# A change to a kernel

A Trainium2 kernel in raw Bass. Each change is traced through the code before it is run; then its result is given, and at the end why.

## The inputs

From the reference program:

~~~python
kernel_name = 'mk_adj_ffn_d1_adj_r2_e1c5f3'
_drawn_inputs = setup_inputs
def setup_inputs(seed: int=0):
    np.random.seed(seed)
    _w = jnp.asarray
    def _rec_inputs():
        import jax
        import jax.numpy as jnp
        _gk = jax.random.key(seed)
        x = -0.0002928 + 1 * jax.random.normal(jax.random.fold_in(_gk, 1), (4096, 256), jnp.float32)
        _w = (1.0 + jnp.arange(4096, dtype=jnp.float32)) ** (-0.5)
        _w = _w / _w.mean()
        _pij = jnp.clip(0.000976562 * _w[:, None] * _w[None, :], 0.0, 1.0)
        _a = jax.random.uniform(jax.random.fold_in(_gk, 2), (4096, 4096)) < _pij
        _a = jnp.logical_or(_a, jnp.eye(4096, dtype=bool))
        _af = _a.astype(jnp.float32)
        _af = _af * jax.random.uniform(jax.random.fold_in(_gk, 3), (4096, 4096), jnp.float32, 0.05, 1)
        adj = _af
        return (x, adj)
    x, adj = _rec_inputs()
    def _L0_gnn_setup():
        import jax, jax.numpy as jnp
        import numpy as np
        N = 4096
        IN_C = 256
        OUT_C = 256
        key = jax.random.key(seed)
        k1, k2, k3 = jax.random.split(key, 3)
        x = jax.random.normal(k1, (N, IN_C), dtype=jnp.float32)
        adj = jax.random.uniform(k2, (N, N), dtype=jnp.float32)
        w = jax.random.uniform(k3, (IN_C, OUT_C), dtype=jnp.float32)
        return {'x': x, 'adj': adj, 'w': w}
    _L0_gnn_all = _L0_gnn_setup()
    _L0_gnn_in = {k: v for k, v in _L0_gnn_all.items() if k in ('w',)}
    del _L0_gnn_all
    def _L0_ffn_setup():
        import jax, jax.numpy as jnp
        import numpy as np
        B, S, H, E, K = (8, 2048, 256, 8, 2)
        key = jax.random.key(seed)
        ks = jax.random.split(key, 7)
        s_h = 1.0 / np.sqrt(H)
        s_2h = 1.0 / np.sqrt(2 * H)
        return {'x': jax.random.normal(ks[0], (B, S, H), dtype=jnp.float32), 'gate_w': jax.random.uniform(ks[1], (H, E), minval=-s_h, maxval=s_h, dtype=jnp.float32), 'gate_b': jax.random.uniform(ks[2], (E,), minval=-s_h, maxval=s_h, dtype=jnp.float32), 'w1': jax.random.uniform(ks[3], (E, H, 2 * H), minval=-s_h, maxval=s_h, dtype=jnp.float32), 'b1': jax.random.uniform(ks[4], (E, 2 * H), minval=-s_h, maxval=s_h, dtype=jnp.float32), 'w2': jax.random.uniform(ks[5], (E, 2 * H, H), minval=-s_2h, maxval=s_2h, dtype=jnp.float32), 'b2': jax.random.uniform(ks[6], (E, H), minval=-s_2h, maxval=s_2h, dtype=jnp.float32)}
    _L0_ffn_all = _L0_ffn_setup()
    _L0_ffn_in = {k: v for k, v in _L0_ffn_all.items() if k in ('gate_w', 'gate_b', 'w1', 'b1', 'w2', 'b2')}
    del _L0_ffn_all
    return {'x': x, 'adj': adj, 'L0_gnn_w': _L0_gnn_in['w'], 'L0_ffn_gate_w': _L0_ffn_in['gate_w'], 'L0_ffn_gate_b': _L0_ffn_in['gate_b'], 'L0_ffn_w1': _L0_ffn_in['w1'], 'L0_ffn_b1': _L0_ffn_in['b1'], 'L0_ffn_w2': _L0_ffn_in['w2'], 'L0_ffn_b2': _L0_ffn_in['b2']}
def setup_inputs(seed=0):
    import zlib
    import numpy as np
    out = dict(_drawn_inputs(seed))
    spreads = {}
    factors = {'L0_ffn_gate_b': 3.717, 'L0_ffn_b1': 8.0, 'L0_ffn_b2': 7.128}
    for name, (base, spread) in spreads.items():
        noise = np.random.default_rng([zlib.crc32(name.encode()), seed]).standard_normal(out[name].shape)
        drawn = base * np.exp(spread * noise) if base else spread * noise
        out[name] = jnp.asarray(drawn.astype(out[name].dtype))
    for name, factor in factors.items():
        out[name] = (out[name] * factor).astype(out[name].dtype)
    return out
~~~

## The kernel

This version passes the check below. Parts that the changes do not touch are left out, as marked.

~~~python
from contextlib import ExitStack
import concourse.bass as bass
from concourse import mybir
F32 = mybir.dt.float32
F32R = mybir.dt.float32r
BF16 = mybir.dt.bfloat16
I32 = mybir.dt.int32
U32 = mybir.dt.uint32
ALU = mybir.AluOpType
ACT = mybir.ActivationFunctionType
AX = mybir.AxisListType
P = 128
N = 4096
C = 256
KC = C // P
NT = N // P
BW = 512
SUB = BW // P
NB = N // BW
RING = 5
SPARE = 4
YT = 2
SLOT = SUB * BW
GUESS = float(0x5F3759DF)
NATURAL = [1, 2, 3, 4, 4, 4, 4, 4]
ORDER = [(0, 0), (1, 0), (2, 0), (3, 0), (1, 1), (2, 1), (3, 1), (0, 1), (2, 2), (3, 2), (0, 2), (1, 2),
# ... lines 27 to 31 left out
CUTS = [[{0}, {1, 2, 3}, {4, 5, 6, 7}], [{0, 1}, {2, 3}, {4, 5, 6, 7}], [{0, 1, 2}, {3, 4, 5, 6, 7}],
        [{0, 1, 2, 3}, {4, 5, 6, 7}], [{0, 1, 2, 3, 4}, {5, 6, 7}], [{0, 1, 2, 3, 4, 5}, {6, 7}],
        [{0, 1, 2, 3, 4, 5, 6}, {7}], [{0, 1, 2, 3, 4, 5, 6, 7}]]
PIECES_AT = [None, (1, 2, 2, 3, 3, 3), (4, 5, 6, 7, 7), (8, 9, 10, 11), (13, 14, 16, 18), (20, 21, 23, 24),
             (26, 28, 30, 32), (33, 34, 36, 37)]
SPARE_UNTIL = (4, 4, 6, 6)
TWO_HALVES = 42
EPS = 1e-5
E = 8
F = 512
KF = F // P
SLOTS = 2 * NT + E - 1
FAR = 3.0e38
CW = 2 * NT
NOTE = 2
PAGES = E * NT
MATRICES = [(0, 0, "both"), (0, 1, "both"), (0, 2, "both"), (0, 3, "both"), (0, 4, "both"), (0, 5, "both"),
            (0, 6, "both"), (0, 7, "both"), (1, 4, "both"), (1, 5, "both"), (1, 0, "both"), (1, 1, "both"),
            (1, 6, "both"), (1, 7, "both"), (1, 3, "both"), (1, 2, "both")]
STAGED = [0, 1, 2, 3, 4, 5, 0, 1, 2, 3, 4, 5, 0]
BETWEEN = [(41, 42, 43), (41, 43, 44), (45, 46, 47)]
RAWS = 2
TOGETHER = 8
LEAVES = (42, 45, 48, 50, 53, 56, 60)
ROUTES = [(7, 6), (5, 4), (1,), (0,), (3,), (2,)]
BY_POOL = (7, 8, 9, 10, 11)
AFTER = ((3, 4, 5, 6), (12, 13, 14, 15))
STAGES = 6
BIASES = 15
SLOT_HOTS = 7
WHOLE = float(2 ** 23)
NOTES = 3
READY = 41
WIDTHS = dict(ident=P, before=P, lane=P, tile=SLOTS, expert=E, step=NT, column=CW, row=1)
def const_slices():
    at, out = 0, {}
    for name, width in WIDTHS.items():
        out[name] = slice(at, at + width)
        at += width
    return out, at
class Chain:
    def __init__(self, eng, sem):
        self.eng, self.sem, self.n = eng, sem, 0
    def step(self, ins):
        self.n += 1
        ins.then_inc(self.sem, 1)
        self.eng.wait_ge(self.sem, self.n)
class Piece:
    def __init__(self, t, runs):
        self.t, self.runs = t, runs
        self.width = runs[0][2]
class Block:
    def __init__(self, i, j):
        self.i, self.j = i, j
        self.diagonal = i == j
        self.sums = j < NATURAL[i]
        self.first = self.closes = False
class Group:
    def __init__(self, i, blocks, whole, ends):
        self.i, self.blocks, self.whole, self.ends = i, blocks, whole, ends
class Unit:
    def __init__(self, u, tile, count):
        self.u, self.tile, self.count = u, tile, count
class Route:
    def __init__(self, u, tile, count, last):
        self.u, self.tile, self.count, self.last = u, tile, count, last
        self.at = 0
def pieces_of(t):
    at, width = NATURAL[t] * BW, N - NATURAL[t] * BW
    tiles = [t * SUB + r for r in range(SUB)]
    out = []
    while width >= SLOT // 2 + BW:
        big = min(SLOT, width)
        out += [Piece(t, [(n, at, big)]) for n in tiles]
        at, width = at + big, width - big
    if width:
        together = max(1, SLOT // width)
        out += [Piece(t, [(n, at, width) for n in tiles[k:k + together]]) for k in range(0, SUB, together)]
    return out
class Plan:
    def __init__(self):
# ... lines 113 to 127 left out
        for n, g in enumerate(self.groups):
            g.n = n
            g.blocks[0].first, g.blocks[-1].closes = True, True
        for g in sorted(groups, key=lambda g: g.blocks[0].n):
            halves = range(2 if g.blocks[-1].n >= TWO_HALVES else 3)
# ... lines 133 to 141 left out
        self.units = [Unit(u, g.i * SUB, SUB) for u, g in enumerate(self.ending[:-1])]
# ... lines 143 to 151 left out
    def scripted(self):
        end = self.mult[-1].n
        steps = range(-1, end + 1)
        evicts, inside, after = ({n: [] for n in steps} for _ in range(3))
        late = []
        for g in self.groups:
            if g is not self.ending[-1]:
                (evicts[g.blocks[-1].n + 2] if g.blocks[-1].n + 2 <= end else late).append(("evict", g))
        loads = {n: [] for n in steps}
        for b in self.mult:
# ... lines 162 to 171 left out
        for t in range(1, NB):
            for p, n in zip(self.pieces[t], PIECES_AT[t], strict=True):
                pieces[n].append(p)
        columns = {}
# ... lines 176 to 196 left out
        for n, steps_of in enumerate(BETWEEN):
            for kind, at in zip(("fetch", "high", "low"), steps_of, strict=True):
                (notes_at if kind == "fetch" else inside)[at].append((kind, n))
        first = list(self.pieces[0])
# ... lines 201 to 232 left out
    def numbered(self):
# ... lines 234 to 272 left out
        self.runs_by = [sum(len(p.runs) for ps_ in self.pieces[:t + 1] for p in ps_) for t in range(NB)]
        late = sorted(range(RING), key=lambda s: -free_at[holders[s]])
        place = {old: new for new, old in enumerate(late)}
        for kind, what in self.script:
            if kind in ("piece", "load") and what.slot < RING:
                what.slot = place[what.slot]
        self.holders = [holders[k] for k in late] + holders[RING:]
def graph_layer(nc, ctx, x, adj, adj_rows, w, gate_w, gate_b, b1, b2, const, rows, notes, sums, consts, at_const, acc,
                ids, dst, gates, tile_expert, due, raw, weights, spare, b1a, b2a):
    plan = Plan()
    units, routes, ending = plan.units, plan.routes, plan.ending
    end = plan.mult[-1]
    def sb(name, shape, dt=F32, ctx=ctx):
        return ctx.enter_context(nc.sbuf_tensor(name, shape, dt))
    def ps(name, shape):
        return ctx.enter_context(nc.psum_tensor(name, shape, F32))
    def sem(name):
        return ctx.enter_context(nc.semaphore(name))
    flat = "p t c -> p (t c)"
    w1r, w1l, w2r = weights.w1r, weights.w1l, weights.w2r
    zr = w1r.rearrange("p e k f -> p (e k f)").rearrange("p (t c) -> p t c", c=C)
# ... lines 294 to 344 left out
    w_raw, xht = sum_v[:, 1, :, 0:C], sum_v[:, 2, :, :]
    ident = consts[:, at_const["ident"]]
    def ring(k):
        return raw[:, k, :, :] if k < RING else spare[k - RING][:, :, :]
    def dinv(tile):
        return roots[:, tile // SUB, 0, tile % SUB:tile % SUB + 1]
    def both(tile):
        return roots[:, tile // SUB, 1, tile % SUB:tile % SUB + 1]
    kept = RING - (STAGES - 2) // 2
    zeros = eb[:, 0, :]
    room = xe[:, :, :, :].rearrange("p h t c -> p (h t c)")
    paged = room[:, 0:P * NOTE * PAGES // P].rearrange("p (c r) -> p c r", c=PAGES // P)
    owner = room[:, P * NOTE * PAGES // P:P * NOTE * PAGES // P + PAGES // P * SLOTS].rearrange("p (c q) -> p c q", q=SLOTS)
    room = room[:, P * NOTE * PAGES // P + PAGES // P * SLOTS:]
    hots_at = E * NT + 4 * E
    def lane_hot(n):
        if n < 8:
            return eb[:, n // 2, n % 2 * P:(n % 2 + 1) * P]
        return xh[:, n // 4 % 2, 2 + n // 2 % 2, n % 2 * P:(n % 2 + 1) * P]
    def slot_hot(n):
        at = hots_at + n % SLOT_HOTS * 2 * SLOTS
        return room[:, at:at + 2 * SLOTS].rearrange("p (d q) -> p d q", d=2)
    ps_prod = ps("ps_prod", [P, 2, SUB, C])
    ps_x = ps("ps_x", [P, 2, BW])
    ps_y = ps("ps_y", [P, 2, BW])
    halves = [ps_prod[:, 0], ps_prod[:, 1], ps_x.rearrange("p h (a c) -> p (h a) c", c=C)]
    xt_parts = [ps_x.rearrange("p h i -> p (h i)"), ps_prod[:, 1].rearrange(flat)]
    y_parts = [ps_y.rearrange("p h i -> p (h i)"), ps_prod[:, 0].rearrange(flat)]
    ps_gate = ps_y[:, 0, 0:NT * E].rearrange("p (t e) -> p t e", e=E)
    ps_deg = ps_y[:, 1, 0:NT]
    ps_rank = ps_y[:, 1, NT:NT + NT * E].rearrange("p (t e) -> p t e", e=E)
    ps_slots = ps_x[:, 0, 0:(NOTE + 2) * SLOTS].rearrange("p (k q) -> p k q", q=SLOTS)
    ps_new = ps_y[:, 1, NT + NT * E:NT + NT * E + E]
    const_loaded = sem("const_loaded")
    w_loaded = sem("w_loaded")
    gate_loaded = sem("gate_loaded")
    x_loaded = [sem(f"x_loaded{i}") for i in range(NB)]
    raw_loaded = [sem(f"raw_loaded{i}") for i in range(RING + SPARE)]
    ones_set = sem("ones_set")
    means_set = sem("means_set")
    w_mean = sem("w_mean")
    w_centred = sem("w_centred")
    w_high = sem("w_high")
    w_low = sem("w_low")
    v_step = sem("v_step")
    moments_ready = sem("moments_ready")
    xt_made = sem("xt_made")
    xt_high = sem("xt_high")
    xt_low = sem("xt_low")
    y_made = sem("y_made")
# ... lines 395 to 404 left out
    pair_done = sem("pair_done")
    acc_added = sem("acc_added")
    e_made = sem("e_made")
    relu_made = sem("relu_made")
# ... lines 409 to 420 left out
    owner_ready = sem("owner_ready")
    slots_made = sem("slots_made")
    hots_made = sem("hots_made")
    hots_used = sem("hots_used")
    x2_stored = [sem(f"x2_stored{i}") for i in range(2)]
    last_stored = [sem("last_rows_stored"), sem("last_x2_stored")]
    tables_set = sem("tables_set")
    number_set = sem("number_set")
    diff_ready = sem("diff_ready")
    exp_ready = sem("exp_ready")
    mask_ready = sem("mask_ready")
    guess_ready = sem("guess_ready")
    p_step = sem("p_step")
    rank_made = sem("rank_made")
    place_ready = sem("place_ready")
    note_ready = sem("note_ready")
    weights_loaded = [sem(f"weights_loaded{n}") for n in range(len(MATRICES))]
    weights_high = sem("weights_high")
    low_by_v = sem("low_by_v")
    low_by_p = sem("low_by_p")
    b_loaded = sem("b_loaded")
    x_strip = x.rearrange("(b t p) c -> b p t c", t=SUB, p=P)
    def of_unit(ap, unit):
        return ap[unit.tile * P:(unit.tile + unit.count) * P, :].rearrange("(t p) c -> p t c", p=P)
    def pairs_by(u):
        return sum(v.count for v in units[:u]) // YT
    def added_by(unit):
        return len(plan.groups) + unit.u - (len(units) - 2) if unit.count == YT else ending[unit.u].n + 1
    def sent_by(u):
        return 16 * 2 * sum(v.count for v in routes[u % NOTES:u:NOTES])
    def low_by(n):
        mine = [k for k in range(n + 1) if MATRICES[k][2] != "high" and (k in BY_POOL) == (n in BY_POOL)]
        return low_by_p if n in BY_POOL else low_by_v, len(mine)
    def stage_of(n):
        early = len(BETWEEN)
        if n < early:
            return sum_v[:, 0 if n >= RAWS else n], -1 if n < RAWS else n - 2 if n == RAWS else n - 1
        k = STAGED[n - early]
        where = ring_end[:, k] if k < STAGES - 2 else sum_v[:, k - STAGES + 2]
        before = [early + m for m in range(n - early) if STAGED[m] == k]
        return where, before[-1] if before else -1 if k < STAGES - 2 else early - 1
    def staged(n):
        where = stage_of(n)[0]
        return where if len(where.shape) == 2 else where.rearrange("p h i -> p (h i)")
    def let_go(eng, n):
        if MATRICES[n][2] == "high":
            eng.wait_ge(weights_high, n + 1)
        else:
            eng.wait_ge(*low_by(n))
    def fetch(eng, n):
        src = matrix(n)[0]
        eng.dma_start(staged(n).rearrange("p (k f) -> p k f", f=src.shape[1]), src.rearrange("(p k) f -> p k f", p=P)
                      ).then_inc(weights_loaded[n], 16)
    def rows_gone(eng, n):
        second, e, _ = MATRICES[n]
        for unit in units if second else ():
            if unit.tile // SUB == e:
                stored = (last_stored[1], 16 * 2) if unit in units[-2:] else (x2_stored[unit.u % 2], 16 * (unit.u // 2 + 1))
                eng.wait_ge(*stored)
                eng.wait_ge(xh_ready, unit.u + 1)
    def parts_free(e):
        return end.n if e // (E // 4) % 2 == 0 else end.n + 1
    def matrix(n):
        second, e, what = MATRICES[n]
        src = (weights.w2 if second else weights.w1)[e]
        parts_of = (weights.w2r, weights.w2l) if second else (weights.w1r, weights.w1l)
        high, low = (v[:, e].rearrange("p k f -> p (k f)") for v in parts_of)
        return src, passing[:, 1] if what == "low" else high, low
    block = ctx.enter_context(nc.Block())
    @block.sync
    def _(sp):
        def load_x(unit):
            if unit.u >= 2:
                sp.wait_ge(x2_ready, unit.u - 1)
            sp.dma_start(xe[:, unit.u % 2, 0:unit.count, :], of_unit(x, unit)).then_inc(xe_loaded[unit.u % 2], 16)
        def store(unit):
            sp.wait_ge(x2_ready, unit.u + 1)
            if unit.u >= 2:
                sp.wait_ge(x2_stored[unit.u % 2], 16 * (unit.u // 2))
            else:
                sp.wait_ge(cleared, 16 * (1 + PAGES // P))
            sp.dma_start(of_unit(sums, unit), acc[:, unit.tile:unit.tile + unit.count, :]
                         ).then_inc(x2_stored[unit.u % 2], 16)
            sp.wait_ge(xh_ready, unit.u + 1)
            sp.dma_start(of_unit(rows, unit), xh[:, unit.u % 2, 0:unit.count, :]
                         ).then_inc(rows_stored[unit.u % 2], 16)
        def free(slot_user):
            if isinstance(slot_user, Piece):
                sp.wait_ge(summed_a, slot_user.n_run)
            elif slot_user:
                sp.wait_ge(a_low, slot_user.n + 1)
                if slot_user.sums:
                    sp.wait_ge(summed_v, slot_user.n_sum)
        for kind, b in plan.script:
# ... lines 515 to 529 left out
            if kind == "z" and b == NB - 1:
                sp.dma_start(gw[:, :, :], gate_w.rearrange("(p k) e -> p k e", p=P)).then_inc(gate_loaded, 16)
                sp.dma_start(gb[:, 0, :], gate_b.partition_broadcast(P)).then_inc(gate_loaded, 16)
            if kind == "x_again":
                sp.wait_ge(z_low, NT)
# ... lines 535 to 537 left out
                if b.u + 2 < len(units):
                    load_x(units[b.u + 2])
                store(b)
            if kind == "fetch":
                if stage_of(b)[1] >= 0:
                    let_go(sp, stage_of(b)[1])
                else:
                    sp.wait_ge(deg_made, max(plan.columns_by))
                fetch(sp, b)
        for n in range(len(BETWEEN), len(MATRICES)):
            older = stage_of(n)[1]
            if older >= 0:
                let_go(sp, older)
            elif STAGED[n - len(BETWEEN)] >= STAGES - 2:
                sp.wait_ge(deg_made, max(plan.columns_by))
            elif STAGED[n - len(BETWEEN)] % 2 == 0:
                free(plan.holders[kept + STAGED[n - len(BETWEEN)] // 2])
            fetch(sp, n)
            if n == BIASES:
                for k in range(kept):
                    free(plan.holders[k])
                sp.dma_start(b1a[:, :, :], b1.rearrange("e f -> (e f)").partition_broadcast(P)).then_inc(b_loaded, 16)
                sp.dma_start(b2a[:, :, :], b2.rearrange("e f -> (e f)").partition_broadcast(P)).then_inc(b_loaded, 16)
        sp.wait_ge(b_loaded, 32)
        for q in range(2):
            sp.wait_ge(rows_stored[q], 16 * len(units[:-2][q::2]))
            sp.wait_ge(x2_stored[q], 16 * len(units[:-2][q::2]))
            sp.wait_ge(last_stored[q], 16 * 2)
    @block.gpsimd
    def _(pool):
        pool.memset(means[:, :], 1.0 / C).then_inc(means_set, 1)
        pool.memset(ones[:, :], 1.0).then_inc(ones_set, 1)
        pool.memset(ones_b[:, :], 1.0).then_inc(tables_set, 1)
        pool.wait_ge(const_loaded, 16)
        pool.tensor_copy(before_b[:, :], consts[:, at_const["before"]]).then_inc(tables_set, 1)
        lane, paged_by = consts[:, at_const["row"]], Chain(pool, p_step)
        paged_by.step(pool.tensor_scalar(page_of[:, 0:1], lane, float(NT), None, ALU.is_ge))
        for k in range(2, P // NT):
            paged_by.step(pool.tensor_scalar(page_of[:, 1:2], lane, float(NT * k), None, ALU.is_ge))
            paged_by.step(pool.tensor_tensor(page_of[:, 0:1], page_of[:, 0:1], page_of[:, 1:2], ALU.add))
        paged_by.step(pool.tensor_scalar(page_of[:, 1:2], page_of[:, 0:1], float(P // NT), None, ALU.add))
        paged_by.step(pool.tensor_scalar(page_at[:, :], page_of[:, 0:1], -float(NT), lane, ALU.mult, ALU.add))
        paged_by.step(pool.tensor_scalar(follows[:, :], page_at[:, :], 1.0, None, ALU.is_ge))
        for k in range(0, SLOTS + 1, 2):
            paged_by.step(pool.memset(before_it[:, max(k - 1, 0):min(k + 1, SLOTS)], 8.0 * k))
# ... lines 583 to 587 left out
        def send_notes(route, part):
            pool.wait_ge(place_ready, route.u + 1)
            pool.wait_ge(note_ready, route.u + 1)
            for n in range(part * SUB, (part + 1) * SUB):
                for k in range(2):
                    to = place[:, route.u % NOTES, k, n:n + 1].bitcast(U32)
                    pool.indirect_dma_start(notes, bass.IndirectOffsetOnAxis(ap=to, axis=0),
                                            note[:, route.u % NOTES, k, n, :], None).then_inc(notes_sent[route.u % NOTES], 16)
        def row_roots(unit):
            step = paged_by.step
            pool.wait_ge(guess_ready, unit.u + 1)
            a, r, tmp = (rp[:, k, 0:unit.count] for k in range(3))
            out = rstd[:, unit.u % 2, 0:unit.count]
            for n in range(3):
                step(pool.tensor_tensor(tmp, r, r, ALU.mult))
                step(pool.tensor_tensor(tmp, tmp, a, ALU.mult))
                step(pool.tensor_scalar(tmp, tmp, -0.5, 1.5, ALU.mult, ALU.add))
                step(pool.tensor_tensor(r if n < 2 else out, tmp, r, ALU.mult))
            step(pool.tensor_tensor(tmp, mv[:, unit.tile:unit.tile + unit.count, 0], out, ALU.mult))
            pool.tensor_scalar(shift[:, unit.u % 2, 0:unit.count], tmp, -1.0, None, ALU.mult).then_inc(shift_ready, 1)
        def low_part(n):
            _, high, low = matrix(n)
            pool.wait_ge(weights_high, n + 1)
            rows_gone(pool, n)
            pool.tensor_tensor(low, staged(n), high.bitcast(F32), ALU.subtract).then_inc(low_by_p, 1)
# ... lines 613 to 634 left out
    def _(act):
        def x_high_part(t):
            act.wait_ge(xt_made, t + 1)
            if t >= 2:
                act.wait_ge(y_made, t - 1)
            act.activation(xtr[:, t % 2, :], xt_parts[t % 2], ACT.Copy).then_inc(xt_high, 1)
        def y_copy(t):
            act.wait_ge(moments_ready, t + 1)
            act.wait_ge(y_made, t + 1)
            act.activation(acc[:, t * SUB:(t + 1) * SUB, :].rearrange(flat), y_parts[t % 2],
                           ACT.Copy).then_inc(y_copied, 1)
        def sum_rows(p):
            act.wait_ge(raw_loaded[p.slot], 16 * p.load)
            line = ring(p.slot).rearrange("p a i -> p (a i)")
            for k, (tile, at, width) in enumerate(p.runs):
                run = line[:, k * width:(k + 1) * width]
                far = int(at > NATURAL[p.t] * BW)
                act.activation(run, run, ACT.Copy, accum_out=sum_a[:, tile, far:far + 1]).then_inc(summed_a, 1)
        def a_high_part(b):
            act.wait_ge(raw_loaded[b.slot], 16 * b.load)
            if b.n >= 2:
                act.wait_ge(block_done, b.n - 1)
            act.activation(ar[:, b.n % 2, :, :], ring(b.slot), ACT.Copy).then_inc(a_high, 1)
        def z_high_part(t):
            act.wait_ge(y_copied, t + 1)
# ... lines 660 to 668 left out
            for n in range(t * SUB, (t + 1) * SUB):
                act.activation(zr[:, n, :], acc[:, n, :], ACT.Copy, scale=both(n)).then_inc(z_high, 1)
        def exps(unit):
            act.wait_ge(acc_added, added_by(unit))
            if unit.u:
                act.wait_ge(x2_ready, unit.u)
            else:
                act.wait_ge(cleared, 16 * (1 + PAGES // P))
            for n in range(unit.tile, unit.tile + unit.count):
                last = act.activation(eb[:, n - unit.tile, :], acc[:, n, :], ACT.Exp, scale=dinv(n))
            last.then_inc(e_made, 1)
        def relus(unit):
            act.wait_ge(e_made, unit.u + 1)
            for n in range(unit.tile, unit.tile + unit.count):
                last = act.activation(acc[:, n, :], acc[:, n, :], ACT.Relu, scale=dinv(n))
            last.then_inc(relu_made, 1)
        def normalise_rows(unit):
            act.wait_ge(shift_ready, min(unit.u + 1, len(units) - 1))
            if unit.u >= 2:
                act.wait_ge(rows_stored[unit.u % 2], 16 * (unit.u // 2))
                act.wait_ge(xh_turned, pairs_by(unit.u - 1))
            half, skip = (unit.u % 2, 0) if unit not in units[-2:] else (1, unit.tile - units[-2].tile)
            for k in range(unit.count):
                at = slice(skip + k, skip + k + 1)
                last = act.activation(xh[:, unit.u % 2, k, :].rearrange("p (c f) -> p f c", c=KC),
                                      acc[:, unit.tile + k, :].rearrange("p (f c) -> p f c", c=KC), ACT.Identity,
                                      bias=shift[:, half, at], scale=rstd[:, half, at])
            last.then_inc(xh_ready, 1)
        def turned_rows(unit):
            for q in range(unit.count // YT):
                m = pairs_by(unit.u) + q
                act.wait_ge(xh_turned, m + 1)
                if m >= 2:
                    act.wait_ge(logits_made, m - 1)
                act.activation(xht[:, m % 2, :], ps_x[:, m % 2, :], ACT.Copy).then_inc(xht_ready, 1)
        def weigh(unit):
            act.wait_ge(diff_ready, unit.u + 1)
            here = slice(unit.at, unit.at + unit.count)
            act.activation(col[:, 1, here], col[:, 0, here], ACT.Exp).then_inc(exp_ready, 1)
        def high_part(n):
            _, high, _ = matrix(n)
            second, e, what = MATRICES[n]
            act.wait_ge(weights_loaded[n], 16)
            if what == "low":
                act.wait_ge(*low_by(n - 1))
                act.wait_ge(weights_high, n)
            elif second:
                act.wait_ge(block_done, parts_free(e))
            else:
                act.wait_ge(block_done, 1 + max(b.n for b in plan.mult if b.j == e))
            act.activation(high, staged(n), ACT.Copy).then_inc(weights_high, 1)
        act.wait_ge(w_centred, 1)
        act.activation(wr[:, :, :], w_raw[:, :, :], ACT.Copy).then_inc(w_high, 1)
        for kind, b in plan.script:
            if kind == "turned_x":
# ... lines 724 to 730 left out
            if kind == "z":
                z_high_part(b)
            if kind == "exp":
                exps(b)
            if kind == "relu":
                relus(b)
            if kind == "norm":
                normalise_rows(b)
            if kind == "turned" and b is not units[-3]:
                turned_rows(b)
            if kind == "weigh":
                weigh(b)
            if kind == "high":
                high_part(b)
        def store_x2(unit):
            act.wait_ge(x2_ready, unit.u + 1)
            act.dma_start(of_unit(sums, unit), acc[:, unit.tile:unit.tile + unit.count, :]
                          ).then_inc(last_stored[1], 16)
        def store_rows(unit):
            act.wait_ge(xh_ready, unit.u + 1)
            act.dma_start(of_unit(rows, unit), xh[:, unit.u % 2, 0:unit.count, :]).then_inc(last_stored[0], 16)
        left, right = units[-2:]
        late = iter(range(len(BETWEEN), len(MATRICES)))
        exps(left)
        relus(left)
        turned_rows(units[-3])
        exps(right)
        relus(right)
        high_part(next(late))
        store_x2(left)
        high_part(next(late))
        high_part(next(late))
        store_x2(right)
        high_part(next(late))
        normalise_rows(left)
        normalise_rows(right)
        weigh(routes[-2])
        turned_rows(left)
        turned_rows(right)
        store_rows(left)
        store_rows(right)
        for n in range(3):
            high_part(next(late))
        weigh(routes[-1])
        for n in late:
            high_part(n)
    @block.vector
    def _(dve):
        chain = Chain(dve, v_step)
        step = chain.step
        def inverse_root(out, a, r, tmp, ready=None):
            step(dve.tensor_scalar(r.bitcast(I32), a.bitcast(I32), -0.5, GUESS, ALU.mult, ALU.add))
            for n in range(3):
                step(dve.scalar_tensor_tensor(tmp, r, -0.5, r, ALU.mult, ALU.mult))
                step(dve.tensor_tensor(tmp, tmp, a, ALU.mult))
                last = dve.scalar_tensor_tensor(r if n < 2 else out, tmp, 1.5, r, ALU.add, ALU.mult)
                if n < 2 or not ready:
                    step(last)
            if ready:
                last.then_inc(ready, 1)
        def moments(first, count, ready=None):
            for k in range(count):
                last = dve.bn_stats(stats[:, k, :], acc[:, first + k, :])
            step(last)
            for k in range(count):
                last = dve.bn_aggr(mv[:, first + k, :], stats[:, k, :])
            if ready:
                last.then_inc(ready, 1)
            else:
                step(last)
        def centre_w():
            dve.wait_ge(w_mean, 1)
            for k in range(KC):
                last = dve.tensor_tensor(w_raw[:, k, :], w_raw[:, k, :], ps_prod[:, 0, 0, :], ALU.subtract)
            last.then_inc(w_centred, 1)
        def x_low_part(t):
            dve.wait_ge(xt_high, t + 1)
            dve.tensor_tensor(xtl[:, t % 2, :], xt_parts[t % 2], xtr[:, t % 2, :].bitcast(F32),
                              ALU.subtract).then_inc(xt_low, 1)
        def sum_block(b):
            dve.wait_ge(raw_loaded[b.slot], 16 * b.load)
            near, far, out = ring(b.slot)[:, 0:2, :], ring(b.slot)[:, 2:4, :], sum_v[:, b.i % 3, :, :]
            if b.older_sum:
                dve.wait_ge(summed_v, b.older_sum)
                step(dve.tensor_tensor(out, out, near, ALU.add))
                dve.tensor_tensor(out, out, far, ALU.add).then_inc(summed_v, 1)
            else:
                if b.i >= 3 and NATURAL[b.i - 3]:
                    dve.wait_ge(deg_made, plan.columns_by[b.i - 3])
                dve.tensor_tensor(out, near, far, ALU.add).then_inc(summed_v, 1)
        def a_low_part(b):
            dve.wait_ge(a_high, b.n + 1)
            dve.tensor_tensor(al[:, b.n % 2, :, :], ring(b.slot), ar[:, b.n % 2, :, :].bitcast(F32),
                              ALU.subtract).then_inc(a_low, 1)
# ... lines 825 to 842 left out
        def z_low_part(t):
            for n in range(t * SUB, (t + 1) * SUB):
                dve.wait_ge(z_high, n + 1)
                dve.scalar_tensor_tensor(zl[:, n, :], acc[:, n, :], both(n), zr[:, n, :].bitcast(F32),
                                         ALU.mult, ALU.subtract).then_inc(z_low, 1)
        def evict(g):
            dve.wait_ge(block_done, g.blocks[-1].n + 1)
            if g.n:
                dve.wait_ge(acc_added, g.n)
            if g.whole:
                for k in range(SUB):
                    n = g.i * SUB + k
                    last = dve.scalar_tensor_tensor(acc[:, n, :], acc[:, n, :], both(n), halves[g.half][:, k, :],
                                                    ALU.mult, ALU.add)
                last.then_inc(acc_added, 1)
            else:
                out = acc[:, g.i * SUB:(g.i + 1) * SUB, :]
                dve.tensor_tensor(out, halves[g.half], out, ALU.add).then_inc(acc_added, 1)
        def evict_pair(q):
            g = ending[-1]
            if q == 0:
                dve.wait_ge(pair_done, 1)
                dve.wait_ge(acc_added, g.n)
            else:
                dve.wait_ge(block_done, end.n + 1)
            out = acc[:, g.i * SUB + q * YT:g.i * SUB + (q + 1) * YT, :]
            dve.tensor_tensor(out, halves[g.half][:, q * YT:(q + 1) * YT, :], out, ALU.add).then_inc(acc_added, 1)
        def x2(unit):
            dve.wait_ge(relu_made, unit.u + 1)
            a = acc[:, unit.tile:unit.tile + unit.count, :]
            step(dve.scalar_tensor_tensor(a, eb[:, 0:unit.count, :], 1.0, a, ALU.min, ALU.add))
            dve.wait_ge(xe_loaded[unit.u % 2], 16 * (unit.u // 2 + 1))
            dve.scalar_tensor_tensor(a, a, -1.0, xe[:, unit.u % 2, 0:unit.count, :], ALU.add, ALU.add
                                     ).then_inc(x2_ready, 1)
        def roots_of_last():
            tiles = slice(units[-2].tile, units[-2].tile + SUB)
            dve.wait_ge(xh_ready, len(units) - 3)
            step(dve.tensor_scalar(rs[:, 2, 0:SUB], mv[:, tiles, 1], EPS, None, ALU.add))
            inverse_root(rstd[:, 1, :], rs[:, 2, 0:SUB], rs[:, 0, 0:SUB], rs[:, 1, 0:SUB])
            dve.scalar_tensor_tensor(shift[:, 1, :], mv[:, tiles, 0], -1.0, rstd[:, 1, :], ALU.mult, ALU.mult
                                     ).then_inc(shift_ready, 1)
# ... lines 884 to 949 left out
        def rank(unit):
            here, tiles = slice(unit.at, unit.at + unit.count), slice(unit.tile, unit.tile + unit.count)
            dve.wait_ge(rank_made, unit.u + 1)
            step(dve.tensor_tensor(lg[:, here, :], ps_rank[:, tiles, :],
                                   region[:, 0:1, :].broadcast_to([P, unit.count, E]), ALU.add))
            last = dve.tensor_tensor(region[:, 0, :], region[:, 0, :], ps_new, ALU.add)
            if unit is routes[-2]:
                last = last.then_inc(place_ready, 1)
                dve.wait_ge(place_ready, unit.u + 1)
            else:
                step(last)
# ... lines 961 to 996 left out
        def owners():
            pick = room[:, E * NT:E * NT + 4 * E].rearrange("p (c k e) -> p c k e", c=2, k=2)
            step(dve.tensor_tensor(pick, page_hot[:, :, :].unsqueeze(2).broadcast_to([P, 2, 2, E]),
                                   ex[:, 0:2, :].unsqueeze(1).broadcast_to([P, 2, 2, E]), ALU.mult))
            step(dve.tensor_reduce(find[:, 0:2, :], pick, AX.X, ALU.add))
            step(dve.tensor_scalar(find[:, 2, :], find[:, 0:2, 0], page_at[:, :], None, ALU.add))
            step(dve.tensor_tensor(find[:, 3, :], find[:, 2, :], find[:, 0:2, 1], ALU.is_ge))
            step(dve.scalar_tensor_tensor(find[:, 2, :], find[:, 3, :], float(P), find[:, 2, :], ALU.mult, ALU.add))
            for k in range(2):
                last = dve.tensor_scalar(owner[:, k, :], consts[:, at_const["tile"]], find[:, 2, k:k + 1], None, ALU.is_equal)
            last.then_inc(owner_ready, 1)
        def tables():
            lane = consts[:, at_const["row"]]
            dve.wait_ge(slots_made, 1)
            dve.tensor_scalar(ids[:, :], ps_slots[:, 0, :], float(N), float(N - 1), ALU.add, ALU.min)
            step(dve.tensor_scalar(owner[:, 0, :], ps_slots[:, 0, :], 0.0, lane, ALU.is_equal, ALU.mult))
            dve.scalar_tensor_tensor(dst[:, :], ps_slots[:, 0, :], float(N), owner[:, 0, :], ALU.add, ALU.add)
            dve.tensor_copy(gates[:, :], ps_slots[:, 1, :])
            dve.tensor_copy(tile_expert[0:1, :], ps_slots[0:1, 2, :])
            dve.scalar_tensor_tensor(due[0:1, :], ps_slots[0:1, 3, :], -16.0, before_it[:, :], ALU.mult, ALU.add)
        def low_part(n):
            _, high, low = matrix(n)
            dve.wait_ge(weights_high, n + 1)
            rows_gone(dve, n)
            dve.tensor_tensor(low, staged(n), high.bitcast(F32), ALU.subtract).then_inc(low_by_v, 1)
# ... lines 1022 to 1074 left out
    def _(pe):
        def transposes(t):
            pe.wait_ge(x_loaded[t], 16)
            if t >= 2:
                pe.wait_ge(xt_low, t - 1)
            for i in range(SUB):
                for k in range(KC):
                    at_ = (i * KC + k) * P
                    last = pe.transpose(xt_parts[t % 2][:, at_:at_ + P], acc[:, t * SUB + i, k * P:(k + 1) * P], ident)
            last.then_inc(xt_made, 1)
        def y_tiles(t):
# ... lines 1086 to 1088 left out
            for i in range(SUB):
                for k in range(KC):
                    at_ = (i * KC + k) * P
                    hi, lo = (v[:, t % 2, at_:at_ + P] for v in (xtr, xtl))
                    for q, (lhs, rhs) in enumerate(((hi, wr), (hi, wl), (lo, wr))):
                        last = pe.matmul(y_parts[t % 2][:, i * C:(i + 1) * C], lhs, rhs[:, k, :],
                                         start=(i % 2 == 0 and k == 0 and q == 0), stop=(k == KC - 1 and q == 2),
                                         skip_group_check=True)
            last.then_inc(y_made, 1)
        def column_sums(t):
            pe.wait_ge(summed_v, plan.sums_by[t])
            if plan.columns_by[t] == 1:
                pe.wait_ge(ones_set, 1)
                pe.wait_ge(y_copied, NB)
            for i in range(SUB):
                for h in range(2):
                    last = pe.matmul(ps_deg[:, t * SUB + i:t * SUB + i + 1], sum_v[:, t % 3, h, i * P:(i + 1) * P],
                                     ones[:, :], start=(h == 0), stop=(h == 1))
            last.then_inc(deg_made, 1)
        def partial(b, sub, i):
            hi, lo = (v[:, b.n % 2, sub, i * P:(i + 1) * P] for v in (ar, al))
            mh, ml = (v[:, b.j * SUB + sub, :] for v in (zr, zl))
            for q, (lhs, rhs) in enumerate(((hi, mh), (hi, ml), (lo, mh))):
                last = pe.matmul(halves[b.group.half][:, i, :], lhs, rhs,
                                 start=(b.first and sub == 0 and i % 2 == 0 and q == 0),
                                 stop=(b.closes and sub == SUB - 1 and q == 2), skip_group_check=True)
            return last
        def product(b):
            pe.wait_ge(a_low, b.n + 1)
            if b.first and b.group.before:
                pe.wait_ge(acc_added, b.group.before.n + 1)
            if b is end:
                for q in range(2):
# ... lines 1122 to 1132 left out
        def turn_rows(unit):
            pe.wait_ge(xh_ready, unit.u + 1)
            if unit.u == 0:
                pe.wait_ge(acc_added, plan.third + 1)
            for q in range(unit.count // YT):
                m = pairs_by(unit.u) + q
                if m >= 2:
                    pe.wait_ge(xht_ready, m - 1)
                for i in range(YT):
                    for k in range(KC):
                        at_ = (i * KC + k) * P
                        last = pe.transpose(ps_x[:, m % 2, at_:at_ + P],
                                            xh[:, unit.u % 2, q * YT + i, k * P:(k + 1) * P], ident)
                last.then_inc(xh_turned, 1)
        def row_logits(unit):
            if unit.chosen:
                pe.wait_ge(mask_ready, unit.chosen)
            for q in range(unit.count // YT):
                m = pairs_by(unit.u) + q
                pe.wait_ge(xht_ready, m + 1)
                for i in range(YT):
                    for k in range(KC):
                        at_ = (i * KC + k) * P
                        last = pe.matmul(ps_gate[:, unit.tile + q * YT + i, :], xht[:, m % 2, at_:at_ + P],
                                         gw[:, k, :], start=(k == 0), stop=(k == KC - 1), skip_group_check=True)
                last.then_inc(logits_made, 1)
        def ranks(unit):
            n, seen = unit.count, mask[:, unit.u % 2, :, :]
            out = ps_rank[:, unit.tile:unit.tile + n, :]
            pe.wait_ge(mask_ready, unit.u + 1)
            if unit.u == 0:
                pe.wait_ge(tables_set, 2)
            else:
                pe.wait_ge(place_ready, unit.u)
            pe.matmul(out, before_b[:, :], seen[:, 0:n, :], start=True, stop=False, skip_group_check=True)
            for k in range(n - 1):
                pe.matmul(out[:, k + 1:n, :], ones_b[:, :], seen[:, k:k + 1, :].broadcast_to([P, n - 1 - k, E]),
                          start=False, stop=(k == n - 2), skip_group_check=True)
            for k in range(n):
                last = pe.matmul(ps_new, ones_b[:, :], seen[:, k, :], start=(k == 0), stop=(k == n - 1),
                                 skip_group_check=True)
            last.then_inc(rank_made, 1)
        pe.wait_ge(w_loaded, 16)
        pe.wait_ge(means_set, 1)
        for k in range(KC):
            last = pe.matmul(ps_prod[:, 0, 0, :], means[:, :], w_raw[:, k, :], start=(k == 0), stop=(k == KC - 1))
        last.then_inc(w_mean, 1)
        pe.wait_ge(const_loaded, 16)
        for kind, b in plan.script:
            if kind == "turned_x":
                transposes(b)
            if kind == "y":
                if b == 0:
                    pe.wait_ge(w_low, 1)
                if b == 1:
                    pe.wait_ge(w_centred, 1)
                y_tiles(b)
            if kind == "columns" and NATURAL[b]:
                column_sums(b)
            if kind == "product":
                product(b)
            if kind == "turn":
                turn_rows(b)
            if kind == "logit":
                if b.u == 0:
                    pe.wait_ge(gate_loaded, 32)
                row_logits(b)
            if kind == "rank":
                ranks(b)
        for unit in units[-2:]:
            turn_rows(unit)
        ranks(routes[-2])
        for unit in units[-2:]:
            row_logits(unit)
        ranks(routes[-1])
        def place_own(route):
            for n in range(route.at * 2, (route.at + route.count) * 2):
                pe.wait_ge(hots_made, n + 1)
                pe.matmul(ps_slots[:, 0:NOTE, :], lane_hot(n), slot_hot(n), start=(n == 0), stop=False,
                          skip_group_check=True).then_inc(hots_used, 1)
        for route in routes[-2:]:
            place_own(route)
        pe.wait_ge(owner_ready, 1)
        for k in range(2):
            for c in range(PAGES // P):
                pe.matmul(ps_slots[0:1, NOTE + k, :], page_of[:, c:c + 1] if k == 0 else follows[:, :], owner[:, c, :],
                          start=False, stop=(c == PAGES // P - 1), skip_group_check=True)
        pe.wait_ge(notes_loaded, 16)
        for k in range(NOTE):
            for c in range(PAGES // P):
                last = pe.matmul(ps_slots[:, k, :], paged[:, c, :].rearrange("p (r d) -> p d r", d=NOTE)[:, k, :],
                                 owner[:, c, :], start=False, stop=(c == PAGES // P - 1), skip_group_check=True)
        last.then_inc(slots_made, 1)
class Weights:
    def __init__(self, nc, ctx, w1, w2):
        self.nc, self.ctx, self.w1, self.w2 = nc, ctx, w1, w2
    def tensor(self, name, chunks, width):
        return self.ctx.enter_context(self.nc.sbuf_tensor(name, [P, E, chunks, width], F32R))
class TileExperts:
    def __init__(self, eng, table, first, end):
        self.eng, self.table, self.first, self.end, self.known = eng, table, first, end, {}
    def around(self, n, q):
        self.n, self.q = n, q
        return self
    def of(self, step):
        n = self.n + step
        if n not in self.known:
            self.known[n] = self.eng.value_load(self.table[0:1, bass.ds(self.q + step, 1)], min_val=0,
                                                max_val=E - 1)
        return self.known[n]
    def ahead(self):
        if self.first <= self.n + 1 < self.end:
            self.of(1)
def experts(nc, ctx, b1a, b2a, rows, sums, consts, at, ids, dst, gates, tile_expert, due, weights, out):
    def sb(name, shape, dt=F32):
        return ctx.enter_context(nc.sbuf_tensor(name, shape, dt))
    def ps(name, shape):
        return ctx.enter_context(nc.psum_tensor(name, shape, F32))
    def sem(name):
        return ctx.enter_context(nc.semaphore(name))
    UNROLL = 16
    RG = 4
    AHEAD = 2
# ... lines 1256 to 1285 left out
    def is_int(q):
        return isinstance(q, int)
# ... lines 1288 to 1300 left out
    def all_added(eng):
        eng.wait_ge(added[0], 16 * ((SLOTS + 1) // 2))
        eng.wait_ge(added[1], 16 * (SLOTS // 2))
    @block.sync
    def _(sp):
        all_added(sp)
        sp.dma_start(out[0:N // 2, :], sums[0:N // 2, :]).then_inc(out_stored, 16)
        sp.wait_ge(out_stored, 16 * 2)
    @block.gpsimd
    def _(pool):
        def gather(q):
            if q >= RG:
                pool.wait_ge(xg_turned, q - RG + 1)
            pool.indirect_dma_start(xg[:, q % RG, :], None, rows,
                                    bass.IndirectOffsetOnAxis(ap=ids[:, q:q + 1].bitcast(U32), axis=0)
                                    ).then_inc(xg_loaded[q % RG], 16)
        def add(q):
            if 1 <= q < 3:
                pool.wait_ge(added[1 - q % 2], 16 * ((q + 1) // 2))
            if q >= 3:
                seen = pool.value_load(due[0:1, q:q + 1], min_val=16, max_val=8 * (SLOTS + 1))
                pool.wait_ge(added[1 - q % 2], seen)
                pool.tensor_tensor(passed[:, q:q + 1], gates[0:1, q:q + 1], gates[0:1, q:q + 1], ALU.mult)
            pool.wait_ge(yo_ready, q + 1)
            pool.indirect_dma_start(sums, bass.IndirectOffsetOnAxis(ap=dst[:, q:q + 1].bitcast(U32), axis=0),
                                    yo[:, q % 2, :], None, compute_op=ALU.add).then_inc(added[q % 2], 16)
# ... lines 1327 to 1334 left out
    def _(act):
        def stage(q, k4, known):
            k = k4 % 2
            if not is_int(q) or q + 1 < SLOTS:
                act.wait_ge(xg_turned, q + 2)
                if not is_int(q) or q >= 0:
                    act.wait_ge(h_made, q + 1)
                act.activation(xgr[:, :], ps_xt[:, 0, 0:C], ACT.Copy).then_inc(xg_high, 1)
            if not is_int(q) or 0 <= q < SLOTS:
                act.wait_ge(h_turned, q + 1)
# ... lines 1345 to 1390 left out
        ident = consts[:, at["ident"]]
# ... lines 1392 to 1437 left out
def graph_then_experts(nc, x, adj, adj_rows, w, gate_w, gate_b, w1, b1, w2, b2, const, out):
    at, width = const_slices()
    rows = nc.dram_tensor("rows", [N, C], F32, kind="Internal").ap()
    notes = nc.dram_tensor("notes", [PAGES * P, NOTE], F32, kind="Internal").ap()
    sums = nc.dram_tensor("sums", [N + P, C], F32, kind="Internal").ap()
    with ExitStack() as whole:
        def sb(ctx, name, shape, dt=F32):
            return ctx.enter_context(nc.sbuf_tensor(name, shape, dt))
# ... lines 1446 to 1466 left out
        b1a = sb(whole, "b1a", [P, E, F])
# ... lines 1468 to 1473 left out
def constants():
    import numpy as np
    lane = np.arange(P)
    table = dict(ident=np.eye(P), before=lane[:, None] < lane[None, :], lane=lane, tile=np.arange(SLOTS),
                 expert=np.arange(E), step=P * np.arange(NT), column=1 + np.arange(CW), row=lane[:, None])
    parts = [np.broadcast_to(table[name], (P, width)) for name, width in WIDTHS.items()]
    return np.ascontiguousarray(np.concatenate(parts, 1).astype(np.float32))
def kernel(**inputs):
# ... lines 1482 to 1493 left out
    args = [nc.dram_tensor(name, v.shape, mybir.dt.from_np(v.dtype), kind="ExternalInput").ap()
            for name, v in arrays.items()]
    args.append(nc.dram_tensor("out_0", (N, C), F32, kind="ExternalOutput").ap())
# ... lines 1497 to 1500 left out
~~~

## The check

Each version is built for the chip and then run in the instruction-level simulator with its race detector on. The run must end, and the outputs must be finite and agree with the reference within bounds. A version can fail by a data race, a semaphore race, a deadlock, NaN or inf, wrong values, a read of memory that it has not written, or a refusal by the build. The simulator fills memory that was never written with NaN and refuses most reads of bytes that still belong to an earlier tile.

## Change 1, to the kernel above

~~~diff
--- before.py
+++ after.py
@@ -57,7 +57,8 @@
 BY_POOL = (7, 8, 9, 10, 11)
 AFTER = ((3, 4, 5, 6), (12, 13, 14, 15))
 STAGES = 6
-BIASES = 15
+BIASES = 8
+FROM = 32
 SLOT_HOTS = 7
 WHOLE = float(2 ** 23)
 NOTES = 3
@@ -370,6 +371,7 @@
     halves = [ps_prod[:, 0], ps_prod[:, 1], ps_x.rearrange("p h (a c) -> p (h a) c", c=C)]
     xt_parts = [ps_x.rearrange("p h i -> p (h i)"), ps_prod[:, 1].rearrange(flat)]
     y_parts = [ps_y.rearrange("p h i -> p (h i)"), ps_prod[:, 0].rearrange(flat)]
+    spread_at = [ps_prod[:, k // 2, k % 2 * 2:k % 2 * 2 + 2, :].rearrange(flat) for k in range(4)]
     ps_gate = ps_y[:, 0, 0:NT * E].rearrange("p (t e) -> p t e", e=E)
     ps_deg = ps_y[:, 1, 0:NT]
     ps_rank = ps_y[:, 1, NT:NT + NT * E].rearrange("p (t e) -> p t e", e=E)
@@ -439,6 +441,9 @@
     low_by_v = sem("low_by_v")
     low_by_p = sem("low_by_p")
     b_loaded = sem("b_loaded")
+    b1_loaded = sem("b1_loaded")
+    b1_spread = sem("b1_spread")
+    b1_kept = sem("b1_kept")
     x_strip = x.rearrange("(b t p) c -> b p t c", t=SUB, p=P)
     def of_unit(ap, unit):
         return ap[unit.tile * P:(unit.tile + unit.count) * P, :].rearrange("(t p) c -> p t c", p=P)
@@ -556,9 +561,9 @@
             if n == BIASES:
                 for k in range(kept):
                     free(plan.holders[k])
-                sp.dma_start(b1a[:, :, :], b1.rearrange("e f -> (e f)").partition_broadcast(P)).then_inc(b_loaded, 16)
+                sp.dma_start(b1a[0:1, :, :], b1.rearrange("(o e) f -> o e f", o=1)).then_inc(b1_loaded, 16)
                 sp.dma_start(b2a[:, :, :], b2.rearrange("e f -> (e f)").partition_broadcast(P)).then_inc(b_loaded, 16)
-        sp.wait_ge(b_loaded, 32)
+        sp.wait_ge(b_loaded, 16)
         for q in range(2):
             sp.wait_ge(rows_stored[q], 16 * len(units[:-2][q::2]))
             sp.wait_ge(x2_stored[q], 16 * len(units[:-2][q::2]))
@@ -749,6 +754,9 @@
         def store_rows(unit):
             act.wait_ge(xh_ready, unit.u + 1)
             act.dma_start(of_unit(rows, unit), xh[:, unit.u % 2, 0:unit.count, :]).then_inc(last_stored[0], 16)
+        def keep_bias(e):
+            act.wait_ge(b1_spread, e + 1)
+            act.activation(b1a[:, e, :], spread_at[e % 4], ACT.Copy).then_inc(b1_kept, 1)
         left, right = units[-2:]
         late = iter(range(len(BETWEEN), len(MATRICES)))
         exps(left)
@@ -759,9 +767,10 @@
         high_part(next(late))
         store_x2(left)
         high_part(next(late))
-        high_part(next(late))
+        keep_bias(0)
         store_x2(right)
-        high_part(next(late))
+        for e in range(1, 4):
+            keep_bias(e)
         normalise_rows(left)
         normalise_rows(right)
         weigh(routes[-2])
@@ -769,9 +778,11 @@
         turned_rows(right)
         store_rows(left)
         store_rows(right)
-        for n in range(3):
+        for n in range(4):
             high_part(next(late))
         weigh(routes[-1])
+        for e in range(4, E):
+            keep_bias(e)
         for n in late:
             high_part(n)
     @block.vector
@@ -1199,6 +1210,16 @@
                 row_logits(b)
             if kind == "rank":
                 ranks(b)
+        def spread_bias(e):
+            if e == 0:
+                pe.wait_ge(b1_loaded, 16)
+                pe.wait_ge(acc_added, added_by(units[-1]))
+            if e >= 4:
+                pe.wait_ge(b1_kept, e - 3)
+            pe.matmul(spread_at[e % 4], ident[0:FROM, 0:1].broadcast_to([FROM, P]), b1a[0:FROM, e, :], start=True, stop=True
+                      ).then_inc(b1_spread, 1)
+        for e in range(E):
+            spread_bias(e)
         for unit in units[-2:]:
             turn_rows(unit)
         ranks(routes[-2])
~~~

### Trace

1. The hunks in order.
- `BIASES` goes from 15 to 8, and `FROM = 32` is new.
- `spread_at` gives four views of `ps_prod`.
- Semaphores `b1_loaded`, `b1_spread` and `b1_kept` are new.
- The SP load of `b1a` now fills partition 0 only and increments `b1_loaded`. The `b_loaded` wait drops to 16.
- ACT gains `keep_bias(e)`, writing `b1a[:, e, :]`. Its `high_part` calls split as 2, 4, 7 instead of 4, 3, 6.
- PE gains `spread_bias(e)`, eight matmuls before the last `turn_rows`.

2. Banks. `ps_prod` is `[P, 2, 4, 256]` fp32, 8192 bytes per partition, four banks. `spread_at[0]` is half 0, rows 0:2, or 2048 bytes. `spread_at[1]` is half 0, rows 2:4, and `spread_at[3]` is half 1, rows 2:4. Each output is 512 fp32, which fills the one bank the Trainium skill (PSUM page) allows a matmul. Since `start=True, stop=True` comes with every matmul, no stale written-bits count.

3. Is `ps_prod` free? PE waits `acc_added` for `added_by(units[-1])`. With count YT and u = len(units)-1 this is len(groups)+1. The increments are one per `evict` for all groups but the last, and two from `evict_pair`, totalling len(groups)+1. Every accumulator is therefore read before the first spread. Afterwards `turn_rows` and `ps_slots` use `ps_x`, and logits and ranks use `ps_y`; none returns to `ps_prod`.

4. Values. The stationary operand is `ident[0:32, 0:1]` broadcast to `[32, 128]`: row 0 is 1.0 and rows 1 to 31 are 0. The moving operand is `b1a[0:32, e, :]`. Output row m is 1.0 * b1[e] plus 31 products of zero. Both operands are fp32 in SBUF, and K = 32 starts at partition 0. The step-0 free axis is ordinary for an access pattern; `ranks` already broadcasts a moving operand. The source `b1` is `[8, 512]`, and `"(o e) f -> o e f"` with o=1 gives `[1, 8, 512]`, matching `b1a[0:1, :, :]`.

5. What lies in `b1a[1:32]`? The DMA no longer writes those partitions, and zero times NaN would be NaN. The load is guarded by `for k in range(kept): free(plan.holders[k])`, with kept = 5 - (6-2)//2 = 3. A ring slot is 4*512*4 = 8192 bytes, so three are 24576. `b1a` is 8*512*4 = 16384 and `b2a` is 8*256*4 = 8192, also 24576 together. The guard and the equal sizes indicate that `b1a` overlays ring slots 0 and 1. Those held blocks of `adj` on all 128 partitions, finite values in [0, 1], rewritten in place by a Copy at most. The placement itself is in graph_then_experts, partly left out. Under it the bytes are written and finite, so the products are exact zeros.

6. Is the stale read ordered? Last users of the slots end in `summed_a`, `a_low` or `summed_v`, which SP waits for in `free`. SP then issues the DMA, and PE waits `b1_loaded` 16. ACT's in-place writes and the earlier loads precede the PE read by that chain. A single DMA on its own semaphore makes 16 a full completion.

7. Does moving the loads from n = 15 to n = 8 strike live bytes? SP's script and the fetches through 8 are already issued. Stages 0 to 3 lie in `ring_end`, and 4 and 5 in `sum_v`. The old load after fetch 15 ran without waiting for the low parts of 10 to 15, which occupy stages 1 to 5 and 0. Hence `b1a` and `b2a` could not overlap any stage, and an earlier load meets only the ring slots that `free` covers.

8. ACT and PE handshake. Spreads 0 to 3 need no `b1_kept`. Spread 4 waits `b1_kept` 1 and reuses bank 0 after `keep_bias(0)`. Spread 7 waits 4, given by `keep_bias(3)`. `keep_bias(e)` waits `b1_spread` e+1. It writes column e on all partitions after matmul e has read it; other matmuls read other columns. `keep_bias(4)` to `keep_bias(7)` read banks 0 to 3, which nobody rewrites.

9. Can ACT reach `keep_bias(3)` while PE is held? ACT needs `turned_rows(units[-3])`, whose transposes and earlier logits PE does in its script. It needs high parts 3 and 4, and `store_x2(right)`, which waits on DVE's `x2`. In the old order PE's `ranks(routes[-2])` came after transposes of rows that depend on `x2(right)`. DVE thus could not wait for that rank before `x2(right)`, so no cycle closes here. SP reaches the bias load after fetch 8, whose older stage is 2, released by a `low_part(2)` from the script.

10. High parts 5 and 6 now come after both `turned_rows`. Does DVE wait for `weights_high` 6 too early? `AFTER = ((3, 4, 5, 6), (12, 13, 14, 15))` names the DVE groups, but their calls are in the omitted DVE tail. If group 3 to 6 stood before `roots_of_last` or before the `diff_ready` of `routes[-2]`, ACT would block in `normalise_rows` or `weigh`, and DVE in `low_part(5)`. The old ACT order ran highs 10 to 15 after `weigh(routes[-1])`, so group 12 to 15 must follow the last route's difference. By the same layout group 3 to 6 would follow that of `routes[-2]`, but that is an inference, since the lines are not visible.

11. With those DVE calls after the difference, ACT's remaining needs are `xh_turned` for left and right. `turn_rows` needs only `xh_ready` and an `xht_ready` count from pairs already copied. `turned_rows(right)` needs `logits_made` for pairs before left, all in the script. ACT therefore arrives at high 5 without DVE's low 5.

12. High 9 moves behind `weigh(routes[-1])`. Pool's `low_part(9)` waits `weights_high` 10. The last difference comes from DVE on PE logits, and the printed lines show no Pool increment between them. The iterator holds 13 items, 3 to 15: 2 + 4 + 7, so `weights_high` stays in matrix order.

13. End of the block. `b_loaded` now gets one increment of 16 and SP waits 16. The `b1` load is consumed by PE, and the final `b1a` writes end ACT work in the same Block, as `tables()` writes `ids` on DVE without a semaphore.

14. Weighing. No printed line shows a race, a bad count or a bank conflict. The riskiest new access is the read of `b1a[1:32]`. It is closed by `free(plan.holders[k])`, the exact size match and the zero rows of `ident`. The second risk is the unseen place of DVE's low parts 5 and 6, where a mismatch would hang. The forecast is that the version passes, with those two reservations.

Verdict before the run: it passes the check (chance of passing: 69 in 100).

### Result

The version read memory that it had not written, or went out of bounds.

~~~text
RuntimeError: Attempt to read data for sbuf tensor b1a (id: 22) accessed memory that's potentially conflicting with
  - raw (line 1466, 
~~~

## Trying a fix

The message, cut after `line 1466,`, says that a read through `b1a` met bytes still held by `raw`; 22 is the id of `b1a`, and 1466 goes with `raw`. `spread_bias(0)` reads `b1a[0:FROM, e, :]`, 32 partitions. The change cut the load from 128 partitions to `b1a[0:1, :, :]`, so partitions 1 to 31 carry only what `raw` left, and the first `keep_bias` write comes after that matmul. The `free` waits order the reuse but write nothing; finite leftovers and zero weights do not make the read legal. A repair can write, through `b1a`, every partition that the matmuls read, before `b1_loaded`. Loading `FROM` rows does so and keeps K = 32. `FROM = 1` would also match, but would change the matmul's shape. No other printed read has this slip.

~~~diff
--- before.py
+++ after.py
@@ -562,5 +562,5 @@
                 for k in range(kept):
                     free(plan.holders[k])
-                sp.dma_start(b1a[0:1, :, :], b1.rearrange("(o e) f -> o e f", o=1)).then_inc(b1_loaded, 16)
+                sp.dma_start(b1a[0:FROM, :, :], b1.rearrange("e f -> (e f)").partition_broadcast(FROM)).then_inc(b1_loaded, 16)
                 sp.dma_start(b2a[:, :, :], b2.rearrange("e f -> (e f)").partition_broadcast(P)).then_inc(b_loaded, 16)
         sp.wait_ge(b_loaded, 16)
~~~

All 32 partitions that each spread reads are now written through `b1a` before `b1_loaded` reaches 16. Rows 1 to 31 hold finite biases and meet zeros of `ident`, so every output row is `b1[e]`. The load keeps the original form with 32 rows for 128, one DMA and the same count. `keep_bias` still fills all 128 partitions afterwards. The remaining risk is a second fault hidden so far, chiefly the left-out place of DVE's low parts 5 and 6, which could deadlock. Chance of passing: 82 in 100.

The patched version passed the check.

The run confirms that the read refusal is gone and that no hidden fault followed, the order in step 10 included; the patched version was not run on a chip. The patch cures the fault by writing all `FROM` partitions that the spreads read, and adds no wait. It gives up the one-row load: 32 partitions are filled instead of 1. `FROM = 1` is another place to mend, but no run tested it.

## Why change 1 failed

The deciding rule is the check's own: most reads of bytes that still belong to an earlier tile are refused, whatever weight the product gives them. Before the change, the load wrote all 128 partitions of `b1a` by `partition_broadcast(P)`, and no printed matmul of this block read it.

On a chip the old bytes in `raw` are ordered before the read by `free`. If they are the finite ring values, as the name `raw` indicates, each contributes 0 times a finite number and the sum is right. Only the checker objects then; that was not run on a chip.

The trace in hindsight. Step 5 went wrong. It saw that "The DMA no longer writes those partitions", then closed with "Under it the bytes are written and finite, so the products are exact zeros". That settles the arithmetic but not the ownership of the bytes, although step 5 itself named the ring as the earlier owner. Step 14 called this read the riskiest and closed it with `free(plan.holders[k])`.

Step 13 says that the final `b1a` writes "end ACT work in the same Block". They do not: `for n in late: high_part(n)` follows `keep_bias(4)` to `keep_bias(7)`. The patched version keeps that arrangement and passes. The reservation in step 10 about the place of the low parts is not borne out, since the patched version has the same ACT order.

To carry over. When a load is narrowed to fewer partitions and an instruction still reads more of them from a buffer that reuses another's bytes, compare written and read partitions under the new name. Zero weights and a wait for the old users do not make the unwritten rows acceptable to this checker.
